# A change to a kernel

A Trainium2 kernel in raw Bass. Each change is traced through the code before it is run; then its result is given, and at the end why.

## The inputs

From the reference program:

~~~python
kernel_name = 'mk_macaron_d2_jaxref_r8_e0b0c8'
~~~

The reference program's inputs, by name, type and shape:

~~~text
L0_attn_x: float32 [4, 512, 128]
L0_attn_wq: float32 [128, 128]
L0_attn_wk: float32 [128, 128]
L0_attn_wv: float32 [128, 128]
L0_attn_out_w: float32 [128, 128]
L0_attn_out_b: float32 [128]
L0_ffn_q_node_w: float32 [15, 128]
L0_ffn_q_node_b: float32 [15]
L0_ffn_q_w1: float32 [16, 128, 64]
L0_ffn_q_b1: float32 [16, 64]
L0_ffn_q_w2: float32 [16, 64, 128]
L0_ffn_q_b2: float32 [16, 128]
L0_ffn_k_node_w: float32 [15, 128]
L0_ffn_k_node_b: float32 [15]
L0_ffn_k_w1: float32 [16, 128, 64]
L0_ffn_k_b1: float32 [16, 64]
L0_ffn_k_w2: float32 [16, 64, 128]
L0_ffn_k_b2: float32 [16, 128]
L0_ffn_v_node_w: float32 [15, 128]
L0_ffn_v_node_b: float32 [15]
L0_ffn_v_w1: float32 [16, 128, 64]
L0_ffn_v_b1: float32 [16, 64]
L0_ffn_v_w2: float32 [16, 64, 128]
L0_ffn_v_b2: float32 [16, 128]
L1_attn_norm_w: float32 [128]
L1_attn_W_in: float32 [128, 512]
L1_attn_conv_w: float32 [256, 4]
L1_attn_conv_b: float32 [256]
L1_attn_W_x: float32 [256, 96]
L1_attn_W_dt: float32 [64, 256]
L1_attn_b_dt: float32 [256]
L1_attn_A_log: float32 [256, 16]
L1_attn_D: float32 [256]
L1_attn_W_out: float32 [256, 128]
L1_ffn_gate_w: float32 [8, 128]
L1_ffn_gate_bias: float32 [8]
L1_ffn_w1: float32 [8, 256, 128]
L1_ffn_w2: float32 [8, 128, 256]
L1_ffn_w3: float32 [8, 256, 128]
L1_ffn_sw1: float32 [256, 128]
L1_ffn_sw2: float32 [128, 256]
L1_ffn_sw3: float32 [256, 128]
~~~

## The kernel

This version passes the check below. Parts that the changes do not touch are left out, as marked.

~~~python
from contextlib import ExitStack
import numpy as np
import concourse.bass as bass
from concourse import mybir
F32 = mybir.dt.float32
F32R = mybir.dt.float32r
BF16 = mybir.dt.bfloat16
ALU = mybir.AluOpType
ACT = mybir.ActivationFunctionType
AX_X = mybir.AxisListType.X
P = 128
T = 512
NT = T // P
BATCHES = 4
PAIRS = BATCHES // 2
LEAVES, LEAF_W, TREES = 16, 64, 3
M1 = LEAVES * LEAF_W // P
STEPS = TREES * M1
EXPERTS, MLPS = 8, 9
MSTEPS = MLPS * 2
# ... lines 21 to 27 left out
LAYERS = ["ffn", "mha", "ffn", "moe", "mamba", "moe"]
UNITS = [(kind, slot) for _ in range(PAIRS) for kind in LAYERS for slot in range(2)]
PER_PAIR = 2 * len(LAYERS)
UNITS_OF_EXPERTS = [u for u, (kind, _) in enumerate(UNITS) if kind == "moe"]
# ... lines 32 to 40 left out
def heads_plan():
# ... lines 42 to 47 left out
    first, second = maxima(0), maxima(1)
    plan[-1] = first[:NS1] + [("vals", 0, 0)] + first[NS1:NS1 + 8]
    first = first[NS1 + 8:]
    for step in range(2 * NS2):
        count = int(1.5 * (step + 1)) - int(1.5 * step)
        plan[step] += first[:count]
        first = first[count:]
# ... lines 55 to 68 left out
    plan[2 * NS2] = [("rows", 1, QUADS - 1), ("ctr", 1, 0), ("out", 1, 0)]
    assert not first and not second
    return plan
NEXT_VALUES = 12
NEXT_MAXIMA = [(19, 51, 1.5)]
HEADS_PLAN = heads_plan()
RING_OF_4 = len(HEADS_PLAN[-1]) - 3
# ... lines 76 to 88 stand in the diff
SPLIT_AT = {(0, i): n for n, i in enumerate(range(8, 24, 2))}
SPLIT_AT.update({(1, i): 8 + n for n, i in enumerate((10, 12, 14))})
SMALL_AT = 8
# ... lines 92 to 108 stand in the diff
    return table.get(i)
MAX_ROW = SLOTS * DH
class Signal:
    def __init__(self, sem, kind, per, step=1):
        self.sem, self.kind, self.per, self.step = sem, kind, per, step
        self.made = 0
    def by(self, instruction):
        self.made += 1
        instruction.then_inc(self.sem, self.step)
    def at(self, k, i):
        assert 0 <= k * self.per + i < self.per * COUNT[self.kind]
        return (k * self.per + i + 1) * self.step
    def whole(self):
        assert self.made == self.per * COUNT[self.kind], (self.made, self.per, self.kind)
def program(nc, A, out):
    with ExitStack() as ctx:
# ... lines 125 to 128 left out
        bank = ctx.enter_context(nc.psum_tensor("bank", [P, 8, T], F32))
        fw1 = [sb(f"fw1_{s}", [P, TREES, M1 * P], F32R) for s in "hl"]
        fw2 = [sb(f"fw2_{s}", [P, TREES, M1, P], F32R) for s in "hl"]
        mw = [sb(f"mw_{s}", [P, MLPS, 4, P], F32R) for s in "hl"]
        mw2 = sb("mw2", [P, MLPS, 2, P])
        aw = [sb(f"aw_{s}", [P, 5, P], F32R) for s in "hl"]
        win = [sb(f"win_{s}", [P, 4, P], F32R) for s in "hl"]
        rw = [sb(f"rw_{s}", [P, 96 + EXPERTS], F32R) for s in "hl"]
# ... lines 137 to 144 left out
        euler = sb("euler", [P, NT, EXPERTS])
# ... lines 146 to 150 left out
        leaf_thr, node_b, norm_w = (col[:, i:i + 1] for i in range(3))
# ... lines 152 to 156 left out
        ident = sb("ident", [P, P])
        cbf = sb("cbf", [P, 3, P], BF16)
        identb, mask_qk, mask_kq = cbf[:, 0, :], cbf[:, 1, :], cbf[:, 2, :]
        tree = sb("tree", [96, TREES, P], BF16)
        pick = sb("pick", [96, 32], BF16)
        X = sb("X", [P, BATCHES, NT, P])
        xn = sb("xn", [P, 2, NT, P])
        xT = [sb(f"xT_{s}", [P, 2, T], F32R) for s in "hl"]
        R = sb("R", [P, 2, TREES, T], BF16)
        xm = [R[:, p, 0:2, :].rearrange("p a t -> p (a t)").bitcast(F32).rearrange("p (t d) -> p t d", t=NT)
              for p in range(2)]
        comb = [R[0:EXPERTS, p, 0:2, :].rearrange("p a t -> p (a t)").bitcast(F32) for p in range(2)]
        cmp = [R[:, p, 1:3, :].rearrange("p a t -> p (a t)").bitcast(F32)
               .rearrange("p (c t a b) -> p c t a b", c=2, t=NT, a=EXPERTS) for p in range(2)]
        dbit = sb("dbit", [96, T], BF16)
# ... lines 172 to 176 left out
        glog, gexp, gsc, gbi, grank, gcmb = (gbuf[:, i] for i in range(6))
# ... lines 178 to 211 left out
        m_sl = sb("m_sl", [P, 2, T], F32, s)
        m_t = sb("m_t", [P, 2, T], F32, s)
        m_h = sb("m_h", [P, 3, T], F32, s)
        m_yT = sb("m_yT", [P, T], F32, s)
# ... lines 216 to 270 left out
        def sig(name, kind, per, step=1):
# ... lines 272 to 283 left out
        unit_done = sem("unit_done")
# ... lines 285 to 291 left out
        g_tr = sig("g_tr", "unit", 1)
        g_xh = sig("g_xh", "unit", 1)
        g_xl = sig("g_xl", "unit", 1)
        t_sc = sig("t_sc", "ffn", 1)
        t_bit = sig("t_bit", "ffn", 1)
        t_cnt = sig("t_cnt", "ffn", TREES)
        t_sel = sig("t_sel", "ffn", TREES)
        e_log = sig("e_log", "moe", 1)
        e_sub = sig("e_sub", "moe", 1)
        e_exp = sig("e_exp", "moe", NT)
        e_prt = sig("e_prt", "moe", 1)
        e_tr = sig("e_tr", "moe", 1)
        e_row = sig("e_row", "moe", 1)
# ... lines 305 to 311 left out
        f_vok = sig("f_vok", "ffn", 1)
# ... lines 313 to 328 left out
        m_b = sig("m_b", "moe", MSTEPS)
# ... lines 330 to 332 left out
        m_ts = sig("m_ts", "moe", 2 * EXPERTS)
        m_hs = sig("m_hs", "moe", MSTEPS)
        m_s2 = sig("m_s2", "moe", MSTEPS)
        m_y = sig("m_y", "moe", 1)
        m_ytr = sig("m_ytr", "moe", 1)
        m_res = sig("m_res", "moe", 1)
# ... lines 339 to 394 left out
        n_hcs = sig("n_hcs", "mamba", 2 * NSTATE)
        n_ya = sig("n_ya", "mamba", 2 * NSTATE)
        n_y = sig("n_y", "mamba", 2)
        n_o = sig("n_o", "mamba", 1)
# ... lines 399 to 405 stand in the diff
            if runs_on(u):
                return
            eng.drain().then_inc(unit_done, 1)
            if u < NU - 1:
                eng.wait_ge(unit_done, done_before(u + 1))
        def batch_of(u):
            return 2 * (u // PER_PAIR) + UNITS[u][1]
# ... lines 413 to 424 left out
        def _(sp):
            def load(dst, src, signal):
                return sp.dma_start(dst, src).then_inc(signal, 16)
# ... lines 428 to 432 left out
            def head_rows(k, side):
                sp.wait_ge(a_prt.sem, a_prt.at(k, 3 * side + 2))
                if k % 2 == 1:
                    for n in range(2):
                        sp.wait_ge(a_ldq[n].sem, a_ldq[n].at(k - 1, 0))
                        sp.wait_ge(a_ldk[n].sem, a_ldk[n].at(k - 1, 1))
                for slot, n, part in PART_RUNS:
                    for odd in range(2):
                        src = a_parts[64 * odd:64 * odd + 64]
                        src = src[:, part:part + 1].to_broadcast([64, n, T]) if side == 0 else src[:, 0:n]
                        dst = stack_dram[side, odd, DH * slot:DH * (slot + n)]
                        a_wr.by(sp.dma_start(dst.rearrange("(c d) h t -> (d h) c t", c=n), src))
            def half_queries(k, n):
                sp.wait_ge(a_wr.sem, a_wr.at(k, 5))
                pairs = slice(4 * n, 4 * n + 4)
                a_ldq[n].by(sp.dma_start(a_qs[n][:], stack_dram[0].rearrange("o r h t -> (o r) h t")[:, pairs]))
            def half_keys(k, n):
                sp.wait_ge(a_wr.sem, a_wr.at(k, 11))
                pairs = slice(4 * n, 4 * n + 4)
                for odd in range(2):
                    a_ldk[n].by(sp.dma_start(a_ks[n][64 * odd:64 * odd + 64, odd::2], stack_dram[1, odd][:, pairs]))
            def combine_rows(k, p):
                sp.wait_ge(e_row.sem, e_row.at(k, 0))
                m_cwr.by(sp.dma_start(comb_dram[p], comb[p]))
# ... lines 457 to 463 stand in the diff
            for dst, name in ((col, "col"), (ident, "ident"), (tree, "tree")):
                load(dst[:], A[name], early_in)
            load(stage_rw, A["rw"], early_in)
# ... lines 467 to 485 left out
            for n, what in enumerate(SPLITS):
                if n >= 2:
                    sp.wait_ge(w_lo.sem, w_lo.at(0, n - 2))
                src = A[what] if isinstance(what, str) else A["mw"][:, what * MW1:(what + 1) * MW1]
                w_in[n % 2].by(sp.dma_start(split_src(n), src))
            for u, (kind, p) in enumerate(UNITS):
                k = kth[u]
                if kind == "mha":
                    if p == 0:
                        sp.wait_ge(unit_done, done_before(u))
                        half_queries(k, 1)
                        half_keys(k, 1)
                    for quad in range(QUADS):
                        if p == 0 and quad == 3:
                            sp.wait_ge(a_s2.sem, a_s2.at(k, NS2 // 2 - 1))
                            half_queries(k + 1, 0)
                            half_keys(k + 1, 0)
                        sp.wait_ge(a_mok.sem, a_mok.at(k, quad))
                        if p == 1:
                            sp.wait_ge(a_mld[quad].sem, a_mld[quad].at(k - 1, 1))
                        a_mwr.by(sp.dma_start(max_dram[quad], a_mT))
                        sp.wait_ge(a_mwr.sem, a_mwr.at(k, quad))
# ... lines 508 to 513 left out
                        if p == 1 and quad == 0:
                            sp.wait_ge(a_s2.sem, a_s2.at(k - 1, NS2 - 1))
                            half_queries(k, 1)
                            half_keys(k, 1)
                if kind == "ffn" and u + 1 < NU and UNITS[u + 1][0] == "mha":
# ... lines 519 to 521 left out
                    if k == 0:
                        sp.wait_ge(rows_in, 64)
                        sp.wait_ge(w_lo.sem, w_lo.at(0, len(SPLITS) - 1))
# ... lines 525 to 529 left out
                if kind == "moe" and u % PER_PAIR >= PER_PAIR - 2:
                    if p == 1:
                        for n in range(2):
                            sp.wait_ge(m_res.sem, m_res.at(k - 1 + n, 0))
                            b = batch_of(u - 1 + n)
                            load(out[b].rearrange("t p d -> p t d"), X[:, b], x_out)
            sp.wait_ge(x_out, 16 * BATCHES)
        @block.gpsimd
        def _(pool):
            pool.memset(half[:], -0.5).then_inc(half_done, 1)
            pool.memset(euler[:], float(np.exp(np.float32(1.0)))).then_inc(init_done, 1)
# ... lines 541 to 546 left out
            def tap(c):
                nc.gpsimd.tensor_scalar(taps[:, c, :], ident[:], conv_w[:, 1, c:c + 1], None, ALU.mult) \
                    .then_inc(taps_done, 1)
            def prologue(u, stage):
                if u == NU:
                    return
                kind, p = UNITS[u]
                k = kth[u]
                if stage == "guess":
                    pool.wait_ge(g_var.sem, g_var.at(u, 0))
                    g_rsq.by(nc.gpsimd.tensor_tensor(y0, ve, half[:, :, 0], ALU.pow))
# ... lines 558 to 570 stand in the diff
                    a_fill.by(nc.gpsimd.memset(other.bitcast(F32), 0.0))
                    pool.wait_ge(a_fill.sem, a_fill.at(pair, 2 * n + odd))
            prologue(0, "guess")
            pool.wait_ge(bias_in, 32)
# ... lines 575 to 580 left out
            for u, (kind, p) in enumerate(UNITS):
                k = kth[u]
                if kind == "ffn":
                    prologue(u + 1, "guess")
                    if u + 1 < NU and UNITS[u + 1][0] == "mha":
                        if k == 1:
                            pool.wait_ge(w_lo.sem, w_lo.at(0, len(SPLITS) - 1))
                        pool.wait_ge(g_rsq.sem, g_rsq.at(u + 1, 0))
# ... lines 589 to 595 stand in the diff
                        a_fill.by(nc.gpsimd.memset(a_v[:, :, :, DH:32], 1.0))
                        prologue(u + 1, "guess")
                    pool.wait_ge(a_vst.sem, a_vst.at(k, 0))
                    for n, heads in enumerate((slice(0, 12), slice(12, 16))):
# ... lines 600 to 603 left out
                    if p == 1:
                        prologue(u + 1, "guess")
# ... lines 606 to 622 left out
        def _(act):
# ... lines 624 to 634 left out
            r_hi.by(act.activation(rw[0][:], stage_rw, ACT.Copy))
# ... lines 636 to 640 left out
            def prologue(u, stage):
                if u == NU:
                    return
                kind, p = UNITS[u]
# ... lines 645 to 651 stand in the diff
                    for t in range(NT):
                        e_exp.by(act.activation(gexp[:, t], glog[:, t], ACT.Exp))
                if stage in HEAD_PARTS and kind == "mha":
                    side, c = divmod(HEAD_PARTS.index(stage), 3)
                    if c == 0:
                        act.wait_ge(a_rotd.sem, a_rotd.at(k, side))
                    else:
                        act.wait_ge(a_res.sem, a_res.at(k, 2 * side + c - 1))
                    if side == 1 and c == 0:
                        act.wait_ge(a_wr.sem, a_wr.at(k, 5))
                    a_prt.by(act.activation(a_parts[:, c, :], a_rot(p)[0], ACT.Copy))
            def ffn(u, k):
                p = UNITS[u][1]
                for i in range(STEPS + 1):
# ... lines 666 to 680 left out
                    if p == 1:
                        if i in (2, 4):
                            copy_pT(k - 1, i // 2)
                            probs(k - 1, i // 2 + 1)
                        if i == 6:
                            copy_pT(k - 1, 3)
                    if i in (11, 19):
                        t = (11, 19).index(i)
                        act.wait_ge(f_s2.sem, f_s2.at(k, M1 * t + M1 - 1))
                        f_evh.by(act.activation((f_q, f_k)[t][0][:], bank[:, 3 + t, :], ACT.Copy))
                    if i in (21, 23):
                        probs(k, (i - 21) // 2)
                    if i == 23:
# ... lines 694 to 700 stand in the diff
                copy_pT(k, 2)
                probs(k, 3)
                copy_pT(k, 3)
            def probs(k, qt):
                act.wait_ge(f_max.sem, f_max.at(k, qt))
                if qt >= 2:
                    act.wait_ge(f_ptr.sem, f_ptr.at(k, qt - 2))
                f_prob.by(act.activation(f_p[:, qt % 2, :], bank[:, 5, :], ACT.Exp, bias=f_s[:, 1, qt:qt + 1],
                                         scale=LEAF_SCALE, accum_out=f_s[:, 2, qt:qt + 1]))
            def copy_pT(k, qt):
                act.wait_ge(f_ptr.sem, f_ptr.at(k, qt))
                f_pok.by(act.activation(f_pT[:, :, qt * P:(qt + 1) * P],
                                        bank[:, 6, :].rearrange("p (t q) -> p t q", t=NT), ACT.Copy))
            def moe(u, k):
                p = UNITS[u][1]
                for i in range(MSTEPS + 1):
                    if i < MSTEPS:
                        act.wait_ge(m_a.sem, m_a.at(k, i))
                        if i >= 4 or (i < 2 and p == 1):
                            act.wait_ge(m_ts.sem, m_ts.at(k, i - 4))
# ... lines 721 to 729 stand in the diff
                    for job, x, n in HEADS_PLAN[-1]:
                        head_job(k, job, n)
                    hand_over(u, 5)
                for s_ in range(NS2):
# ... lines 734 to 772 left out
            def mamba(u, k):
# ... lines 774 to 801 left out
                for n in range(NSTATE):
# ... lines 803 to 806 left out
                    act.wait_ge(n_cr.sem, n_cr.at(k, n))
                    if n >= 2:
                        act.wait_ge(n_hcs.sem, n_hcs.at(k, 2 * n - 3))
                    n_csc.by(act.activation(n_cs[:, n % 2, :], bank[:, 0, :], ACT.Copy))
# ... lines 811 to 817 stand in the diff
            bias_part(96, rest_b)
            tree_split(0, 1)
            for u, (kind, p) in enumerate(UNITS):
                {"ffn": ffn, "moe": moe, "mha": mha, "mamba": mamba}[kind](u, kth[u])
                unit_end(act, u)
        @block.vector
        def _(dve):
            V = nc.vector
            def bias_rest(first, src, n):
                dve.wait_ge(b_hi.sem, b_hi.at(0, n))
                b_lo.by(V.tensor_tensor(rest_b[first:P], src[first:P], parts_b[first:P], ALU.subtract))
# ... lines 829 to 846 left out
            def step(ins):
                steps[0] += 1
                ins.then_inc(dve_step, 1)
# ... lines 850 to 855 left out
            def stats(src):
                for t in range(NT):
                    ins = V.bn_stats(st[:, t, :], src[:, t, :])
                step(ins)
                for t in range(NT):
                    ins = V.bn_aggr(mv[:, t, :], st[:, t, :])
                step(ins)
            def prologue(u, stage):
# ... lines 864 to 873 left out
                if stage == "rows":
# ... lines 875 to 877 left out
                    for t in range(NT):
                        ins = V.tensor_scalar(xn[:, p, t, :], X[:, batch_of(u), t, :], mv[:, t, 0:1], rstd[:, t:t + 1],
                                              ALU.subtract, ALU.mult)
                    if kind == "mamba":
                        step(ins)
                        stats(xn[:, p])
                        step(V.tensor_tensor(y2, mv[:, :, 0], mv[:, :, 0], ALU.mult))
                        step(V.tensor_tensor(y2, y2, mv[:, :, 1], ALU.add))
                        r_var.by(V.tensor_scalar(ve, y2, EPS, None, ALU.add))
                    else:
                        g_xn.by(ins)
                if stage == "rms" and kind == "mamba":
                    dve.wait_ge(r_rsq.sem, r_rsq.at(k, 0))
                    dve.wait_ge(r_var.sem, r_var.at(k, 0))
                    newton()
                    for t in range(NT):
                        ins = V.tensor_scalar(xm[p][:, t, :], xn[:, p, t, :], rstd[:, t:t + 1], None, ALU.mult)
# ... lines 895 to 910 stand in the diff
                    if stage in HEAD_RESIDUALS:
                        residual(k, p, *divmod(HEAD_RESIDUALS.index(stage), 2))
# ... lines 913 to 931 stand in the diff
                step(V.tensor_reduce(gsum, gexp, AX_X, ALU.add))
                step(V.reciprocal(grec, gsum))
                step(V.tensor_tensor(gsc, gexp, per_token(grec), ALU.mult))
                step(V.tensor_tensor(gbi, gsc, gate_b[:].unsqueeze(1).to_broadcast([P, NT, EXPERTS]), ALU.add))
            def ranks(cmp):
                full = [P, NT, EXPERTS, EXPERTS]
                other = gbi.unsqueeze(2).to_broadcast(full)
                own = gbi.unsqueeze(3).to_broadcast(full)
                V.tensor_tensor(cmp[:, 0], other, own, ALU.is_gt)
                step(V.tensor_tensor(cmp[:, 1], other, own, ALU.is_equal))
                step(V.tensor_tensor(cmp[:, 1], cmp[:, 1], tri[:].unsqueeze(1).to_broadcast(full), ALU.mult))
                step(V.tensor_tensor(cmp[:, 0], cmp[:, 0], cmp[:, 1], ALU.add))
                step(V.tensor_reduce(grank, cmp[:, 0], AX_X, ALU.add))
            def combine():
                e_prt.by(V.scalar_tensor_tensor(gcmb, grank, 1.5, gsc, ALU.is_lt, ALU.mult))
            def add_rows(b, src, scale=1.0):
                return V.scalar_tensor_tensor(flat(X[:, b]), src, scale, flat(X[:, b]), ALU.mult, ALU.add)
            def ffn(u, k, p):
                for i in range(STEPS):
# ... lines 951 to 959 left out
                    if p == 1:
                        if i == 0:
                            rows_of_v(k - 1)
                        if i in (1, 3):
                            score_max(k - 1, 2 + i // 2)
                        if i == 7:
                            weighted(k - 1, batch_of(u - 1))
                    hand_over(u, i - FFN_LAG * p)
                    if i in (11, 19):
                        t = (11, 19).index(i)
                        dve.wait_ge(f_evh.sem, f_evh.at(k, t))
                        f_evl.by(V.tensor_tensor((f_q, f_k)[t][1][:], bank[:, 3 + t, :], (f_q, f_k)[t][0][:].bitcast(F32),
                                                 ALU.subtract))
                    if i in (20, 22):
                        score_max(k, (i - 20) // 2)
# ... lines 975 to 980 stand in the diff
                weighted(k, batch_of(u))
            def low_part(n):
                dve.wait_ge(w_hi.sem, w_hi.at(0, n))
                w_lo.by(V.tensor_tensor(split_dst(n, 1), split_src(n), split_dst(n, 0).bitcast(F32), ALU.subtract))
            def rows_of_v(k):
                dve.wait_ge(f_vtr.sem, f_vtr.at(k, 0))
                f_vok.by(V.tensor_copy(f_v[:], bank[:, 3, :].rearrange("p (t d) -> p t d", t=NT)))
            def weighted(k, b):
                dve.wait_ge(f_prob.sem, f_prob.at(k, 3))
                step(V.reciprocal(f_s[:, 3, :], f_s[:, 2, :]))
                step(V.tensor_scalar(f_s[:, 4, :], f_s[:, 3, :], 0.5, None, ALU.mult))
                dve.wait_ge(f_pv.sem, f_pv.at(k, NT - 1))
                for qt in range(NT):
                    ins = V.scalar_tensor_tensor(X[:, b, qt, :], bank[:, 4, qt * P:(qt + 1) * P], f_s[:, 4, qt:qt + 1],
                                                 X[:, b, qt, :], ALU.mult, ALU.add)
                step(ins)
            def score_max(k, qt):
                dve.wait_ge(f_sco.sem, f_sco.at(k, qt))
                step(V.tensor_reduce(f_s[:, 0, qt:qt + 1], bank[:, 5, :], AX_X, ALU.max))
                f_max.by(V.tensor_scalar(f_s[:, 1, qt:qt + 1], f_s[:, 0, qt:qt + 1], -LEAF_SCALE, None, ALU.mult))
            def moe(u, k, p):
                for i in range(MSTEPS):
                    e, m = MLP_ORDER[i // 2], i % 2
# ... lines 1004 to 1010 stand in the diff
                    if i >= 3 or p == 1:
                        dve.wait_ge(m_s2.sem, m_s2.at(k, i - 3))
# ... lines 1013 to 1027 stand in the diff
                if p == 0:
                    for n, (job, x, which) in enumerate(HEADS_PLAN[-1]):
                        head_job(k, job, which, b)
                        if n == NS1 - 1:
                            hand_over(u, 0)
                        if n == NS1 + 3:
                            hand_over(u, 2)
                    hand_over(u, 6)
                V.tensor_tensor(X[:, b], X[:, b], out_b[:].unsqueeze(1).to_broadcast([P, NT, P]), ALU.add)
# ... lines 1037 to 1044 left out
            def normalise(k, g):
# ... lines 1046 to 1050 left out
                src = bank[:, job_bank(HEADS_JOBS.index(("rows", k % 2, g))), :].rearrange("p (t c w) -> p t c w", t=NT, c=4)
# ... lines 1052 to 1069 left out
            def head_job(k, job, n, batch):
# ... lines 1071 to 1076 left out
                if job == "slot":
# ... lines 1078 to 1080 left out
                    src = bank[:, job_bank(HEADS_JOBS.index((job, k % 2, n))), 0:nh * w].rearrange("p (h w) -> p h w", w=w)
# ... lines 1082 to 1091 left out
            def mamba(u, k, p):
# ... lines 1093 to 1098 left out
                for c in range(1, 4):
                    ins = V.scalar_tensor_tensor(n_cv[:, 0, :], n_xp[:, 0, c:c + T], conv_w[:, 0, c:c + 1],
# ... lines 1101 to 1124 left out
                for n in range(NSTATE):
# ... lines 1126 to 1131 left out
                    for m in range(NHALF):
# ... lines 1133 to 1137 left out
                        n_scan.by(V.tensor_tensor_scan(n_h[:, m, :], n_da[:, m, :], drive(m), 0.0,
                                                       ALU.mult, ALU.add))
                    hand_over(u, n)
                for at in range(NSTATE, NSTATE + 2):
                    hand_over(u, at)
                dve.wait_ge(n_scan.sem, n_scan.at(k, 2 * NSTATE - 1))
                for m in range(2):
                    dve.wait_ge(n_ya.sem, n_ya.at(k, 2 * NSTATE - 2 + m))
                    step(V.scalar_tensor_tensor(n_db[:, m, :], n_xc[:, m, :], d_skip[:, m:m + 1], bank[:, 2 + m, :],
                                                   ALU.mult, ALU.add))
                    n_y.by(V.tensor_tensor(n_db[:, m], n_db[:, m], n_sz[:, m], ALU.mult))
                dve.wait_ge(n_o.sem, n_o.at(k, 0))
# ... lines 1150 to 1156 stand in the diff
            for u, (kind, p) in enumerate(UNITS):
                {"ffn": ffn, "moe": moe, "mha": mha, "mamba": mamba}[kind](u, kth[u], p)
                unit_end(dve, u)
        @block.tensor
        def _(pe):
            mm = nc.tensor.matmul
            pe.wait_ge(early_in, 16 * NEARLY)
            def product(dst, w, x, start=True, stop=True):
                mm(dst, w[0], x[0], start=start, stop=False)
                mm(dst, w[0], x[1], start=False, stop=False)
                return mm(dst, w[1], x[0], start=False, stop=stop)
            def xs(p):
                return [xT[0][:, p, :], xT[1][:, p, :]]
            def rows(dst, src, idn):
                for t in range(NT):
                    ins = nc.tensor.transpose(dst(t), src(t), idn)
                return ins
            def back(b, src):
                return rows(lambda t: bank[:, b, t * P:(t + 1) * P], lambda t: src[:, t * P:(t + 1) * P], ident[:])
            def prologue(u, stage):
                if u == NU:
                    return
                kind, p = UNITS[u]
                k = kth[u]
# ... lines 1181 to 1198 stand in the diff
                        pe.wait_ge(w_lo.sem, w_lo.at(0, SPLITS.index("aw")))
                        pe.wait_ge(g_xl.sem, g_xl.at(u, 0))
                    else:
                        pe.wait_ge(a_took.sem, a_took.at(k, n - 1))
                    a_proj.by(product(bank[:, 7, :], [aw[c][:, n, :] for c in range(2)], xs(p)))
                if kind == "moe":
                    if stage == "first":
# ... lines 1206 to 1217 stand in the diff
            def ffn(u, k, p):
                x = xs(p)
                ready(u)
                pe.wait_ge(t_sel.sem, t_sel.at(k, TREES - 1))
                for i in range(STEPS + 2):
# ... lines 1223 to 1234 left out
                    if i >= 2:
                        i2 = i - 2
                        t, m = divmod(i2, M1)
                        acc = bank[:, 3 + t % 2, :]
                        pe.wait_ge(f_lo.sem, f_lo.at(k, i2))
                        if i2 == 2 * M1:
                            pe.wait_ge(f_evl.sem, f_evl.at(k, 0))
                        if i2 == 0 and p == 1:
                            pe.wait_ge(f_vok.sem, f_vok.at(k - 1, 0))
                        if k == 0 and m == 0:
                            pe.wait_ge(fw_lo.sem, fw_lo.at(0, 2 * t + 1))
                        if m == 0:
                            mm(acc, b2w[:, t, :], R[:, p, t, :], start=True, stop=False)
                        f_s2.by(product(acc, [fw2[c][:, t, m, :] for c in range(2)],
                                        [f_h[c][:, i2 % 4, :] for c in range(2)], start=False, stop=m == M1 - 1))
                    if p == 1 and i < FFN_LAG + 1:
                        attend(k - 1, ATTEND_AT.get(i, ()))
                    hand_over(u, i - FFN_LAG * p)
                    if i in (21, 23):
# ... lines 1254 to 1260 stand in the diff
                    if what == "values":
                        pe.wait_ge(f_evh.sem, f_evh.at(k, 2))
                        f_vtr.by(back(3, f_vT))
                    else:
                        {"score": score, "turn": turn, "weigh": weigh}[what](k, qt)
# ... lines 1266 to 1272 left out
            def turn(k, qt):
# ... lines 1274 to 1278 left out
            def weigh(k, qt):
                pe.wait_ge(f_pok.sem, f_pok.at(k, qt))
                pe.wait_ge(f_vok.sem, f_vok.at(k, 0))
                for kt in range(NT):
                    ins = mm(bank[:, 4, qt * P:(qt + 1) * P], f_pT[:, kt, qt * P:(qt + 1) * P], f_v[:, kt, :],
                             start=kt == 0, stop=kt == NT - 1)
                f_pv.by(ins)
            def moe(u, k, p):
                x = xs(p)
# ... lines 1288 to 1290 left out
                for i in range(MSTEPS + 2):
                    if i < MSTEPS:
                        e, m = MLP_ORDER[i // 2], i % 2
                        if i >= 4 or (i < 2 and p == 1):
                            pe.wait_ge(m_ts.sem, m_ts.at(k, i - 4))
# ... lines 1296 to 1320 stand in the diff
                    for job, x, which in HEADS_PLAN[-1]:
                        head_job(k, job, which)
                    hand_over(u, 4)
                for s_ in range(NS2 + 3 * p):
                    at = NS2 * p + s_
                    if s_ < NS2:
                        g, kt, pair = s_ // (2 * NT), s_ // 2 % NT, s_ % 2
# ... lines 1328 to 1332 left out
                        for n in range(2):
# ... lines 1334 to 1337 left out
                            ins = mm(bank[:, b, 0:P], identb, mask_kq, start=False, stop=True)
# ... lines 1339 to 1348 left out
            def weigh_heads(k, tile):
# ... lines 1350 to 1358 left out
                for c in range(4):
                    ring = (2 * tile + c // 2) % 4
                    ins = mm(bank[32 * c:32 * c + 32, 6, kt * P:T], a_v[:, kt, 4 * g + c, :],
# ... lines 1362 to 1374 left out
            def head_job(k, job, n):
# ... lines 1376 to 1378 left out
                if job == "vals":
                    pe.wait_ge(g_xl.sem, g_xl.at(UNITS_OF_HEADS[k], 0))
                    p = k % 2
                    for t in range(NT):
                        ins = product(bank[:, b, t * P:(t + 1) * P], [xT[c][:, p, t * P:(t + 1) * P] for c in range(2)],
                                      [aw[c][:, 4, :] for c in range(2)])
                    a_vpr.by(ins)
                if job == "slot":
# ... lines 1387 to 1390 left out
                    for c in range(nh):
# ... lines 1392 to 1394 left out
                        ins = mm(bank[:, b, c * w + qt * P:(c + 1) * w], identb, mask_qk, start=False, stop=True)
# ... lines 1396 to 1406 left out
                if job == "out":
                    pe.wait_ge(a_cok.sem, a_cok.at(k, 0))
                    for t in range(NT):
                        ins = mm(bank[:, b, t * P:(t + 1) * P], a_o[:, t * P:(t + 1) * P], owT[:], start=True, stop=True)
                    a_out.by(ins)
            def mamba(u, k, p):
# ... lines 1413 to 1418 left out
                for c in range(4):
                    ins = mm(bank[:, 5, :], taps[:, c, :], n_xp[:, 1, c:c + T], start=c == 0, stop=c == 3)
                n_cvp.by(ins)
                for m in range(2):
                    pe.wait_ge(n_sil.sem, n_sil.at(k, 2 + m))
                    ins = mm(bank[0:96, 4, :], wx[:, m, :], n_xc[:, m, :], start=m == 0, stop=m == 1)
# ... lines 1425 to 1432 left out
                for n in range(NSTATE + 2):
# ... lines 1434 to 1442 left out
                    if n >= 2:
                        for m in range(2):
                            pe.wait_ge(n_hcs.sem, n_hcs.at(k, 2 * n - 4 + m))
                            n_ya.by(mm(bank[:, 2 + m, :], ident[:], n_hc[:, m, :], start=n == 2, stop=n == NSTATE + 1))
                    hand_over(u, n)
                hand_over(u, NSTATE + 2)
                pe.wait_ge(n_y.sem, n_y.at(k, 1))
                for t in range(NT):
                    for m in range(2):
                        ins = mm(bank[:, 6, t * P:(t + 1) * P], n_db[:, m, t * P:(t + 1) * P], wout[:, m, :],
                                 start=m == 0, stop=m == 1)
# ... lines 1454 to 1460 stand in the diff
                {"ffn": ffn, "moe": moe, "mha": mha, "mamba": mamba}[kind](u, kth[u], p)
                unit_end(pe, u)
        for signal in signals:
            signal.whole()
def constants():
# ... lines 1466 to 1485 left out
    tree = np.zeros((96, TREES, P), f)
# ... lines 1487 to 1523 left out
def layouts(a):
# ... lines 1525 to 1533 left out
    rw, col = zeros(P, 96 + EXPERTS), zeros(P, 20)
# ... lines 1535 to 1544 left out
    mw, mw2 = zeros(P, MLPS, 4, P), zeros(P, MLPS, 2, P)
# ... lines 1546 to 1562 left out
    for at, name in ((13, "conv_b"), (15, "b_dt"), (17, "D")):
# ... lines 1564 to 1583 left out
~~~

## The check

Each version is built for the chip and then run in the instruction-level simulator with its race detector on. The run must end, and the outputs must be finite and agree with the reference within bounds. A version can fail by a data race, a semaphore race, a deadlock, NaN or inf, wrong values, a read of memory that it has not written, or a refusal by the build. The simulator fills memory that was never written with NaN and refuses most reads of bytes that still belong to an earlier tile.

## Change 1, to the kernel above

~~~diff
--- before.py
+++ after.py
@@ -76,13 +76,17 @@
 HEADS_JOBS = [job for step in sorted(HEADS_PLAN) for job in HEADS_PLAN[step]]
 DVE_STAGES = {0: "stats", 2: "rows", 4: "rms", 6: "low", 8: "first", 10: "second", 12: "third",
               14: "fourth", 15: "ranks", 16: "combine", 17: "row"}
-POOL_STAGES = {0: "guess", 3: "rms", 8: "exp 0", 9: "exp 1", 10: "exp 2", 11: "exp 3"}
+POOL_STAGES = {0: "guess", 3: "rms"}
 ACT_STAGES = {5: "high", 8: "exp 0"}
 PE_STAGES = {4: "turn", 7: "first", 9: "second", 11: "third", 13: "fourth", 18: "weights"}
 HEAD_DVE_STAGES = {0: "stats", 2: "rows", 6: "low", 7: "first", 9: "second", 10: "third", 11: "fourth", 12: "k first",
                    14: "k second", 15: "k rest", 16: "k last"}
 HEAD_ACT_STAGES = {5: "high", 10: "q 0", 11: "q 1", 12: "q 2", 15: "k 0", 16: "k 1", 17: "k 2"}
 HEAD_PE_STAGES = {4: "turn", 7: "first", 9: "second", 12: "k first", 14: "k second"}
+PAIR_DVE_STAGES = {0: "stats", 1: "rows", 4: "low", 6: "first", 8: "fourth", 9: "choice", 10: "row"}
+PAIR_POOL_STAGES = {0: "guess", 6: "exps"}
+PAIR_ACT_STAGES = {4: "high"}
+PAIR_PE_STAGES = {3: "turn", 5: "first", 11: "weights"}
 FFN_LAG = 7
 TREE_SPLIT_AT = {0: (1, 0), 2: (1, 1), 4: (2, 0), 6: (2, 1)}
 SPLITS = ["aw"] + list(range(MLPS)) + ["win"]
@@ -92,17 +96,21 @@
 MOE_LAG = 2
 ATTEND_AT = {0: [("values", 0)], 1: [("score", 2), ("turn", 1)], 3: [("turn", 2), ("score", 3)],
              5: [("weigh", 0), ("weigh", 1), ("weigh", 2), ("turn", 3)], 7: [("weigh", 3)]}
-EXPS = [f"exp {t}" for t in range(NT)]
 HEAD_PARTS = [f"{side} {c}" for side in "qk" for c in range(3)]
 HEAD_ROTATIONS = ["first", "second", "k first", "k second"]
 HEAD_RESIDUALS = ["third", "fourth", "k rest", "k last"]
 HEAD_LAG = {0: -6, 1: 11}
-def stage_at(table, i, kind):
+def stage_at(table, i, kind, host):
     late = ("turn", "high", "low")
     if kind == "mha" and table is not POOL_STAGES:
         for own, ahead in ((DVE_STAGES, HEAD_DVE_STAGES), (ACT_STAGES, HEAD_ACT_STAGES), (PE_STAGES, HEAD_PE_STAGES)):
             if table is own:
                 return ahead.get(i)
+    if kind == "moe" and host == "moe":
+        for own, pair in ((DVE_STAGES, PAIR_DVE_STAGES), (POOL_STAGES, PAIR_POOL_STAGES),
+                          (ACT_STAGES, PAIR_ACT_STAGES), (PE_STAGES, PAIR_PE_STAGES)):
+            if table is own:
+                return pair.get(i)
     if kind == "mamba":
         kept = late + ("stats", "rows", "rms", "guess")
         table = {n + 2 * (name in late): name for n, name in table.items() if name in kept}
@@ -399,7 +407,18 @@
         kth = [sum(1 for v in UNITS[:u] if v[0] == UNITS[u][0]) for u in range(len(UNITS))]
         NU = len(UNITS)
         def runs_on(u):
-            return UNITS[u] in (("ffn", 0), ("moe", 0), ("mha", 0))
+            return UNITS[u] in (("ffn", 0), ("moe", 0), ("mha", 0)) or tail_follows(u)
+        def tail_follows(u):
+            return UNITS[u] == ("ffn", 1) and u + 1 < NU and UNITS[u + 1][0] == "moe"
+        def moe_lag(u):
+            if UNITS[u][1] == 1:
+                return MOE_LAG
+            return FFN_LAG if tail_follows(u - 1) else 0
+        def stage_bank(u):
+            return 5 if u and UNITS[u - 1][0] == "moe" else 7
+        def y_bank(p):
+            return (3, 6)[p]
+        Y_ROWS = 4
         def done_before(u):
             return 4 * sum(not runs_on(v) for v in range(u))
         def unit_end(eng, u):
@@ -457,7 +476,7 @@
                 sp.wait_ge(m_cwr.sem, m_cwr.at(k, 0))
                 for n in range(EXPERTS // 2):
                     if p == 0 and n == 3:
-                        sp.wait_ge(unit_done, done_before(UNITS_OF_EXPERTS[k]))
+                        sp.wait_ge(m_s2.sem, m_s2.at(k, 8))
                     m_cld[n].by(sp.dma_start(m_c[p][n],
                                              comb_dram[p, 2 * n:2 * n + 2].unsqueeze(0).to_broadcast([P, 2, T])))
             batch(0)
@@ -558,13 +577,13 @@
                 if stage == "rms" and kind == "mamba":
                     pool.wait_ge(r_var.sem, r_var.at(k, 0))
                     r_rsq.by(nc.gpsimd.tensor_tensor(y0, ve, half[:, :, 0], ALU.pow))
-                if stage in EXPS and kind == "moe" and UNITS[u - 1][0] == "moe":
-                    t = EXPS.index(stage)
+                if stage == "exps":
                     pool.wait_ge(e_sub.sem, e_sub.at(k, 0))
-                    e_exp.by(nc.gpsimd.tensor_tensor(gexp[:, t], euler[:, t], glog[:, t], ALU.pow))
+                    for t in range(NT):
+                        e_exp.by(nc.gpsimd.tensor_tensor(gexp[:, t], euler[:, t], glog[:, t], ALU.pow))
             def hand_over(u, i):
                 if u + 1 < NU:
-                    prologue(u + 1, stage_at(POOL_STAGES, i, UNITS[u + 1][0]))
+                    prologue(u + 1, stage_at(POOL_STAGES, i, UNITS[u + 1][0], UNITS[u][0]))
             def blank(pair, n):
                 for odd in range(2):
                     other = a_ks[n][64 * (1 - odd):64 * (1 - odd) + 64, odd::2]
@@ -589,7 +608,7 @@
                         blank(kth[u + 1] // 2, 0)
                 if kind == "moe":
                     for i in range(MSTEPS):
-                        hand_over(u, i - MOE_LAG * p)
+                        hand_over(u, i - moe_lag(u))
                 if kind == "mha":
                     if p == 0:
                         blank(k // 2, 1)
@@ -645,7 +664,7 @@
                 k = kth[u]
                 if stage == "high":
                     act.wait_ge(g_tr.sem, g_tr.at(u, 0))
-                    g_xh.by(act.activation(xT[0][:, p, :], bank[:, 7, :], ACT.Copy,
+                    g_xh.by(act.activation(xT[0][:, p, :], bank[:, stage_bank(u), :], ACT.Copy,
                                            scale=norm_w if kind == "mamba" else 1.0))
                 if stage == "exp 0" and kind == "moe" and UNITS[u - 1][0] != "moe":
                     act.wait_ge(e_sub.sem, e_sub.at(k, 0))
@@ -694,7 +713,7 @@
                         copy_pT(k, 0)
                 act.wait_ge(f_s2.sem, f_s2.at(k, STEPS - 1))
                 f_evh.by(act.activation(f_vT[:], bank[:, 3, :], ACT.Copy))
-                if p == 0:
+                if runs_on(u):
                     return
                 copy_pT(k, 1)
                 probs(k, 2)
@@ -721,9 +740,16 @@
                         elif i >= 2:
                             act.wait_ge(m_hs.sem, m_hs.at(k, i - 2))
                         m_silu.by(act.activation(m_sl[:, i % 2, :], bank[:, i % 2, :], ACT.Silu))
-                    hand_over(u, i - MOE_LAG * p)
+                    hand_over(u, i - moe_lag(u))
+                    if tail_follows(u - 1):
+                        kf = kth[u - 1]
+                        if i in (2, 4):
+                            copy_pT(kf, i // 2)
+                            probs(kf, i // 2 + 1)
+                        if i == 6:
+                            copy_pT(kf, 3)
                 act.wait_ge(m_s2.sem, m_s2.at(k, MSTEPS - 1))
-                m_y.by(act.activation(m_yT[:], bank[:, 6, :], ACT.Copy))
+                m_y.by(act.activation(m_yT[:], bank[:, y_bank(p), :], ACT.Copy))
             def mha(u, k):
                 p = UNITS[u][1]
                 if p == 0:
@@ -811,7 +837,7 @@
                     hand_over(u, n)
             def hand_over(u, i):
                 if u + 1 < NU:
-                    prologue(u + 1, stage_at(ACT_STAGES, i, UNITS[u + 1][0]))
+                    prologue(u + 1, stage_at(ACT_STAGES, i, UNITS[u + 1][0], UNITS[u][0]))
             for stage in ACT_STAGES.values():
                 prologue(0, stage)
             act.wait_ge(b_lo.sem, b_lo.at(0, 1))
@@ -895,16 +921,16 @@
                     g_xn.by(ins)
                 if stage == "low":
                     dve.wait_ge(g_xh.sem, g_xh.at(u, 0))
-                    g_xl.by(V.scalar_tensor_tensor(xT[1][:, p, :], bank[:, 7, :], norm_w if kind == "mamba" else 1.0,
+                    g_xl.by(V.scalar_tensor_tensor(xT[1][:, p, :], bank[:, stage_bank(u), :], norm_w if kind == "mamba" else 1.0,
                                                    xT[0][:, p, :].bitcast(F32), ALU.mult, ALU.subtract))
                 if kind == "ffn":
                     if stage == "first":
                         dve.wait_ge(t_sc.sem, t_sc.at(k, 0))
-                        t_bit.by(V.tensor_scalar(dbit[:], bank[0:96, 7, :], node_b[0:96], 0.0, ALU.add, ALU.is_ge))
+                        t_bit.by(V.tensor_scalar(dbit[:], bank[0:96, stage_bank(u), :], node_b[0:96], 0.0, ALU.add, ALU.is_ge))
                     if stage in ("second", "third", "fourth"):
                         t = ("second", "third", "fourth").index(stage)
                         dve.wait_ge(t_cnt.sem, t_cnt.at(k, t))
-                        t_sel.by(V.tensor_scalar(R[:, p, t, :], bank[:, 7, :], leaf_thr, None, ALU.is_ge))
+                        t_sel.by(V.tensor_scalar(R[:, p, t, :], bank[:, stage_bank(u), :], leaf_thr, None, ALU.is_ge))
                 if kind == "mha":
                     if stage in HEAD_ROTATIONS:
                         rotate(k, p, *divmod(HEAD_ROTATIONS.index(stage), 2))
@@ -913,19 +939,19 @@
                 if kind == "moe":
                     if stage == "first":
                         dve.wait_ge(e_log.sem, e_log.at(k, 0))
-                        raw = bank[:, 7, 0:NT * EXPERTS].rearrange("p (t e) -> p t e", t=NT)
+                        raw = bank[:, stage_bank(u), 0:NT * EXPERTS].rearrange("p (t e) -> p t e", t=NT)
                         step(V.tensor_reduce(gmax, raw, AX_X, ALU.max))
                         e_sub.by(V.tensor_tensor(glog, raw, per_token(gmax), ALU.subtract))
                     if stage == "fourth":
                         dve.wait_ge(e_exp.sem, e_exp.at(k, NT - 1))
                         scores()
-                    if stage == "ranks":
+                    if stage in ("ranks", "choice"):
                         ranks(cmp[p])
-                    if stage == "combine":
+                    if stage in ("combine", "choice"):
                         combine()
                     if stage == "row":
                         dve.wait_ge(e_tr.sem, e_tr.at(k, 0))
-                        e_row.by(V.tensor_copy(comb[p], bank[0:EXPERTS, 7, :]))
+                        e_row.by(V.tensor_copy(comb[p], bank[0:EXPERTS, stage_bank(u), :]))
             def per_token(v):
                 return v.unsqueeze(2).to_broadcast([P, NT, EXPERTS])
             def scores():
@@ -975,6 +1001,8 @@
                 if p == 0:
                     return
                 hand_over(u, STEPS - FFN_LAG)
+                if runs_on(u):
+                    return
                 rows_of_v(k)
                 score_max(k, 2)
                 score_max(k, 3)
@@ -1004,7 +1032,7 @@
                     dve.wait_ge(m_b.sem, m_b.at(k, i))
                     dve.wait_ge(m_silu.sem, m_silu.at(k, i))
                     if e < EXPERTS:
-                        m_ts.by(V.tensor_tensor(m_t[:, m, :], m_sl[:, m, :], bank[:, 2 + m, :], ALU.mult))
+                        m_ts.by(V.tensor_tensor(m_t[:, m, :], m_sl[:, m, :], bank[:, (2, 7)[m], :], ALU.mult))
                         dve.wait_ge(m_ts.sem, m_ts.at(k, 2 * e + m))
                         if m == 0 and e % 2 == 0:
                             dve.wait_ge(m_cld[e // 2].sem, m_cld[e // 2].at(k, 0))
@@ -1013,15 +1041,23 @@
                     if e < EXPERTS:
                         m_hs.by(V.tensor_tensor(m_h[:, i % 3, :], m_t[:, m, :], m_c[p][e // 2][:, e % 2, :], ALU.mult))
                     else:
-                        m_hs.by(V.tensor_tensor(m_h[:, i % 3, :], m_sl[:, m, :], bank[:, 2 + m, :], ALU.mult))
+                        m_hs.by(V.tensor_tensor(m_h[:, i % 3, :], m_sl[:, m, :], bank[:, (2, 7)[m], :], ALU.mult))
                     if i == 1 and p == 1:
                         mixed(k - 1, batch_of(u - 1))
-                    hand_over(u, i - MOE_LAG * p)
+                    if tail_follows(u - 1):
+                        kf = kth[u - 1]
+                        if i == 0:
+                            rows_of_v(kf)
+                        if i in (1, 3):
+                            score_max(kf, 2 + i // 2)
+                        if i == 7:
+                            weighted(kf, batch_of(u - 1))
+                    hand_over(u, i - moe_lag(u))
                 if p == 1:
                     mixed(k, batch_of(u))
             def mixed(k, b):
                 dve.wait_ge(m_ytr.sem, m_ytr.at(k, 0))
-                m_res.by(add_rows(b, bank[:, 7, :], 0.5))
+                m_res.by(add_rows(b, bank[:, Y_ROWS, :], 0.5))
                 dve.wait_ge(m_res.sem, m_res.at(k, 0))
             def mha(u, k, p):
                 b = batch_of(u)
@@ -1150,7 +1186,7 @@
                 add_rows(b, bank[:, 6, :])
             def hand_over(u, i):
                 if u + 1 < NU:
-                    prologue(u + 1, stage_at(DVE_STAGES, i, UNITS[u + 1][0]))
+                    prologue(u + 1, stage_at(DVE_STAGES, i, UNITS[u + 1][0], UNITS[u][0]))
             for stage in DVE_STAGES.values():
                 prologue(0, stage)
                 first_splits(stage)
@@ -1181,18 +1217,18 @@
                 if stage == "turn":
                     pe.wait_ge(g_xn.sem, g_xn.at(u, 0))
                     src = xm[p] if kind == "mamba" else xn[:, p]
-                    g_tr.by(rows(lambda t: bank[:, 7, t * P:(t + 1) * P], lambda t: src[:, t, :], ident[:]))
+                    g_tr.by(rows(lambda t: bank[:, stage_bank(u), t * P:(t + 1) * P], lambda t: src[:, t, :], ident[:]))
                 if kind == "ffn":
                     if stage == "first":
                         pe.wait_ge(g_xl.sem, g_xl.at(u, 0))
-                        t_sc.by(product(bank[0:96, 7, :], [rw[0][:, 0:96], rw[1][:, 0:96]], xs(p)))
+                        t_sc.by(product(bank[0:96, stage_bank(u), :], [rw[0][:, 0:96], rw[1][:, 0:96]], xs(p)))
                     if stage == "second":
                         pe.wait_ge(t_bit.sem, t_bit.at(k, 0))
-                        t_cnt.by(mm(bank[:, 7, :], tree[:, 0, :], dbit[:], start=True, stop=True))
+                        t_cnt.by(mm(bank[:, stage_bank(u), :], tree[:, 0, :], dbit[:], start=True, stop=True))
                     if stage in ("third", "fourth"):
                         t = ("third", "fourth").index(stage) + 1
                         pe.wait_ge(t_sel.sem, t_sel.at(k, t - 1))
-                        t_cnt.by(mm(bank[:, 7, :], tree[:, t, :], dbit[:], start=True, stop=True))
+                        t_cnt.by(mm(bank[:, stage_bank(u), :], tree[:, t, :], dbit[:], start=True, stop=True))
                 if kind == "mha" and stage in HEAD_ROTATIONS:
                     n = HEAD_ROTATIONS.index(stage)
                     if n == 0:
@@ -1206,12 +1242,12 @@
                         pe.wait_ge(g_xl.sem, g_xl.at(u, 0))
                         for t in range(NT):
                             x = [xT[c][:, p, t * P:(t + 1) * P] for c in range(2)]
-                            ins = product(bank[:, 7, t * EXPERTS:(t + 1) * EXPERTS], x,
+                            ins = product(bank[:, stage_bank(u), t * EXPERTS:(t + 1) * EXPERTS], x,
                                           [rw[0][:, 96:104], rw[1][:, 96:104]])
                         e_log.by(ins)
                     if stage == "weights":
                         pe.wait_ge(e_prt.sem, e_prt.at(k, 0))
-                        e_tr.by(rows(lambda t: bank[0:EXPERTS, 7, t * P:(t + 1) * P], lambda t: gcmb[:, t, :], ident[:]))
+                        e_tr.by(rows(lambda t: bank[0:EXPERTS, stage_bank(u), t * P:(t + 1) * P], lambda t: gcmb[:, t, :], ident[:]))
             def ready(u):
                 kind, p = UNITS[u]
                 pe.wait_ge(g_xl.sem, g_xl.at(u, 0))
@@ -1254,7 +1290,7 @@
                         score(k, (i - 21) // 2)
                     if i == 24:
                         turn(k, 0)
-                if p == 1:
+                if p == 1 and not runs_on(u):
                     attend(k, [item for at in sorted(ATTEND_AT) for item in ATTEND_AT[at]])
             def attend(k, items):
                 for what, qt in items:
@@ -1296,25 +1332,27 @@
                         elif i >= 2:
                             pe.wait_ge(m_hs.sem, m_hs.at(k, i - 2))
                         m_a.by(product(bank[:, i % 2, :], [mw[c][:, e, m, :] for c in range(2)], x))
-                        m_b.by(product(bank[:, 2 + i % 2, :], [mw[c][:, e, 2 + m, :] for c in range(2)], x))
+                        if i == 1:
+                            pe.wait_ge(e_row.sem, e_row.at(k, 0))
+                        m_b.by(product(bank[:, (2, 7)[i % 2], :], [mw[c][:, e, 2 + m, :] for c in range(2)], x))
                     if i >= 2:
                         i2 = i - 2
                         e, m = MLP_ORDER[i2 // 2], i2 % 2
                         pe.wait_ge(m_hs.sem, m_hs.at(k, i2))
-                        if i2 == 0 and p == 1:
-                            pe.wait_ge(m_y.sem, m_y.at(k - 1, 0))
-                        m_s2.by(mm(bank[:, 6, :], mw2[:, e, m, :], m_h[:, i2 % 3, :],
+                        if i2 == 0 and tail_follows(u - 1):
+                            pe.wait_ge(f_vok.sem, f_vok.at(kth[u - 1], 0))
+                        m_s2.by(mm(bank[:, y_bank(p), :], mw2[:, e, m, :], m_h[:, i2 % 3, :],
                                    start=i2 == 0, stop=i2 == MSTEPS - 1))
-                    if i == 1:
-                        pe.wait_ge(e_row.sem, e_row.at(k, 0))
-                    hand_over(u, i - MOE_LAG * p)
+                    if tail_follows(u - 1):
+                        attend(kth[u - 1], ATTEND_AT.get(i, ()))
+                    hand_over(u, i - moe_lag(u))
                     if i == 1 and p == 1:
                         rows_of_y(k - 1)
                 if p == 1:
                     rows_of_y(k)
             def rows_of_y(k):
                 pe.wait_ge(m_y.sem, m_y.at(k, 0))
-                m_ytr.by(back(7, m_yT))
+                m_ytr.by(back(Y_ROWS, m_yT))
             def mha(u, k, p):
                 if p == 0:
                     ready(u)
@@ -1454,7 +1492,7 @@
                 n_o.by(ins)
             def hand_over(u, i):
                 if u + 1 < NU:
-                    prologue(u + 1, stage_at(PE_STAGES, i, UNITS[u + 1][0]))
+                    prologue(u + 1, stage_at(PE_STAGES, i, UNITS[u + 1][0], UNITS[u][0]))
             for stage in PE_STAGES.values():
                 prologue(0, stage)
             for u, (kind, p) in enumerate(UNITS):
~~~

### Trace

1. Hunks, in order.
 - Tables: `POOL_STAGES` loses the exps. `PAIR_*_STAGES` are added, with `row` at 10 instead of 17. `stage_at` takes a host.
 - `runs_on` now includes an `ffn` slot 1 followed by `moe`. New helpers: `moe_lag`, `stage_bank` (5 or 7), `y_bank` (3 or 6), `Y_ROWS` 4.
 - SP: the load of `m_c[0][3]` waits on `m_s2.at(k, 8)` instead of `unit_done`.
 - Pool: one `exps` stage, new lag.
 - ACT: stage bank, early return in `ffn`, ffn tail inside `moe`, `m_yT` read from `y_bank`.
 - DVE: stage bank, `choice`, tail inside `moe`, gate bank `(2, 7)[m]`, `mixed` reads bank 4.
 - PE: stage bank, `e_row` wait moved ahead of `m_b(1)`, the `m_y(k-1)` wait replaced by `f_vok`, `attend` inside `moe`, rows of y into bank 4.

2. Barriers. Order per pair: ffn0 ffn1 mha0 mha1 ffn0 ffn1 moe0 moe1 mamba0 mamba1 moe0 moe1. Only the second ffn1 newly runs on. `unit_end` returns before both its increment and its wait, and `done_before` counts with the same `runs_on`, so the barrier totals agree.

3. Does the ffn tail in moe0 deadlock?
 - PE i=0 does `values`, and DVE i=0 does `rows_of_v`.
 - PE i=1 does score 2 and turn 1. DVE i=1 takes max 2. ACT i=2 does `copy_pT` 1 and probs 2.
 - PE i=2 waits `f_vok`, given by DVE at i=0.
 - PE i=3 does turn 2 and score 3. DVE i=3 takes max 3. ACT i=4 does probs 3.
 - PE i=5 does the weighs and turn 3. ACT i=6 copies 3. PE i=7 weighs 3, and DVE i=7 runs `weighted`.
 
 Each wait looks to an earlier or equal trip whose own inputs are already issued. No cycle appears.

4. PSUM in moe0 after ffn1.
 - Bank 3: values are read by `rows_of_v`, then y starts at i=2 behind `f_vok`.
 - Bank 7: moe0's router used it. `m_b(1)` comes after `pe.wait_ge(e_row.sem, e_row.at(k, 0))`, which follows the last DVE read.
 - Bank 5: the last reader is probs 3. Turn for moe1 comes at i=3+7=10, after the probs 3 result was already needed by the turn/weigh chain. The body of `turn` is left out, but `weigh(3)` waits `f_pok` 3, which ACT issues after probs 3.
 - Bank 4: `weighted` at i=7 precedes moe1's `rows_of_y`, since PE has since waited on `m_hs` 17.

5. moe1. y goes to bank 6 while ACT reads moe0's y from bank 3, so the dropped `m_y(k-1)` wait has no shared bank left. The second `rows_of_y` writes bank 4 after `m_hs(k,17)`, later on DVE than `mixed(k-1)` at i=1. Stage work for mamba0 or ffn0 in bank 5 follows `e_row` of moe1, so that bank is free.

6. SBUF of the tail. `X[:, b1]` is written by `weighted` at i=7, and `hand_over(u, 0)` (stats for moe1) comes later in the same trip. Whether `m_sl`, `m_t` or `m_h` share bytes with `f_q`, `f_p` or `f_pT` is in left-out lines; nothing printed decides it.

7. Pair stages on time? At lag 7, DVE's last argument is 17-7=10 (`row`), and PE reaches 19-7=12, so `weights` at 11 is met at i=18. DVE's row at i=17 waits for PE i=18, whose `m_hs` 16 was given at DVE i=16. At lag 0, row is at i=10 and weights at i=11. PE i=11 needs `m_hs` 9 and `e_prt` from DVE i=9. This also closes. The signal counts stay: `exps` gives NT increments of `e_exp`, once per unit.

8. The load of `m_c[0][3]`. `m_s2.at(k, 8)` is the PE matmul at i=10. DVE first needs `m_cld[3]` at expert 6. `m_ts.at(k, 2 * e + m)` directly after the increment forces experts in ascending order, so expert 6 is at i=12 at the earliest. With the shared MLP first, as the `m_hs`/`m_ts` waits suggest, it is at i=14. The load does not block itself.

9. What else raises `m_cld[3]`? `combine_rows` runs for both slots with `m_cld[n].by(sp.dma_start(m_c[p][n], ...))`, the semaphore indexed by n alone. moe1's call begins on `e_row.at(k+1, 0)`, then a `comb_dram` write and `m_cwr`, then four loads. In the old code `row` was at 17 with lag 0 in moe0. DVE had passed its `m_cld[3]` wait at i=14 before e_row(k+1) existed, so load k was known complete before load k+1 was issued.

10. Now take moe0 after mamba1: `tail_follows(u - 1)` is false, so `moe_lag` is 0 and `row` runs at DVE i=10.
 - m_cld[0] was waited at i=2 and m_cld[1] at i=6. m_cld[2] was waited at i=10, before `hand_over`. These three are closed.
 - m_cld[3]: load k is issued after PE i=10. SP then waits e_row(k+1), satisfied after PE i=11's `weights`, and `m_cwr`, and issues load k+1 on the same semaphore.
 - Neither wait implies that load k landed. DVE's wait `m_cld[3].at(k, 0)`, value 16(k+1), may come at i=14, after load k+1 was issued.

11. Does queue order save it? Both loads are on SP. The Trainium skill's DMA page says completion is not FIFO per issuing engine, and that two DMAs in flight sharing one semaphore can fill each other's count. So 16(k+1) can be met by part of load k plus part of load k+1. The whole body of `combine_rows` is printed and has no `m_cld` wait. The caller's lines are left out; a wait there on moe0's late progress would order it, but none is printed.

12. ffn-hosted case: row is at i=17, after the DVE wait at i=14, so load k is complete before load k+1. The fault is confined to the two mamba-hosted pairs.

13. Weighing. Tail order, bank reuse and barrier counts close on printed lines. The open place is `m_cld[3]`, with two unordered loads incrementing it before the wait for the first, exposed by moving `row` from 17 to 10. The detector should report this as a semaphore race when the first mamba-hosted moe0 runs. The remaining doubt is unseen allocation overlap, which would be a data race and met earlier, and the unseen caller of `combine_rows`.

Verdict before the run: it fails with a semaphore race (chance of passing: 24 in 100).

### Result

The version failed with a semaphore race.

~~~text
SemaphoreRace: DVE (I-5527) waits for semaphore $169 m_cld_3 >= 48, which can be met by SP (I-231) (incremented it to 48) and also by SP (I-238) (incremented it to 64): on hardware the wait may pass after either.
~~~

## Trying a fix

Steps 9 to 11 already found this: `m_cld_3 >= 48` is DVE's wait for k = 2, I-231 is that load, and I-238, reaching 64, is the next slot's load. The repair must order I-238 after I-231's completion, so SP waits on `m_cld[n]` before each slot 1 load.

~~~diff
--- before.py
+++ after.py
@@ -478,4 +478,6 @@
                     if p == 0 and n == 3:
                         sp.wait_ge(m_s2.sem, m_s2.at(k, 8))
+                    if p == 1:
+                        sp.wait_ge(m_cld[n].sem, m_cld[n].at(k - 1, 0))
                     m_cld[n].by(sp.dma_start(m_c[p][n],
                                              comb_dram[p, 2 * n:2 * n + 2].unsqueeze(0).to_broadcast([P, 2, T])))
~~~

SP now issues each slot 1 load only after the slot 0 load on the same semaphore has given its full count, so no later increment can stand in for it. The awaited loads are already issued, so no cycle arises, and the increment counts stay. The row stage can remain at 10. The risk left is a second fault hidden by this one, such as shared bytes between `m_c[1]` and buffers whose allocation is left out. Chance of passing: 80 in 100.

The patched version passed the check.

The run confirms that ordering each slot 1 load behind the completed slot 0 load clears the race; the version was not run on a chip. The word "must" in the try is too strict: issuing I-238 only after DVE's wait had passed would also have removed the race. The patch cures the fault and keeps `row` at 10. It gives up having both `m_cld[3]` loads in flight at once. For n = 0 to 2 the added waits are redundant, since DVE has waited for those loads before the next `e_row`.

## Why change 1 failed

An increment that a wait did not count, but that could stand in for one it did, is safe only when ordered after that wait or after the increments it counted; the Trainium skill's page on DMA adds that loads in flight on one semaphore can fill each other's count. Before the change, `row` at 17 put the next load behind DVE's wait. On a chip DVE could read stale `m_c[0][3]`; not run.

The trace in hindsight. The trace's verdict was right. Steps 9 to 11 decided it, and they hold: the shared semaphore, `row` at trip 10 against a later wait, and two loads in flight on SP that can fill each other's count. Step 6 rested on left-out allocations and step 11 on the left-out caller of `combine_rows`. The first result settles the caller: no hidden wait orders the loads. The pass of the patched version settles, for the simulator's checks, the overlap doubt of step 6. The shared MLP first in step 8, and with it trip 14, remains an inference, since `MLP_ORDER` is left out; the race stands at trip 12 as well.

To carry over. When a change moves a producer stage earlier, compare its new trip with every consumer wait on a DMA semaphore that successive units share, and check that the loads each wait counts are waited for before a load that it does not count can be issued on that semaphore.
